# A change to a kernel

A Trainium2 kernel in Tile. Each change is traced through the code before it is run; then its result is given, and at the end why.

## The inputs

The reference program's inputs, by name, type and shape:

~~~text
x: float32 [64, 64, 256]
cond_1024: float32 [64, 256]
L0_cond_conv_b: float32 [256]
L0_cond_Wp: float32 [256, 128]
L0_cond_bp: float32 [128]
L0_cond_Ws: float32 [256, 64]
L0_cond_bs: float32 [64]
L0_cond_A_log: float32 [64]
L0_cond_dt_log: float32 [64]
L0_cond_Wo: float32 [64, 256]
L0_cond_bo: float32 [256]
L0_attn_query_proj: float32 [16, 16, 256]
L0_attn_key_proj: float32 [16, 16, 256]
L0_attn_value_proj: float32 [16, 64, 256]
L0_attn_output_proj: float32 [256, 16, 64]
L0_cond2_weight: float32 [256, 256]
L0_ffn_norm1_w: float32 [256]
L0_ffn_w1: float32 [1024, 256]
L0_ffn_act_scale: float32 [1]
L0_ffn_act_bias: float32 [1]
L0_ffn_norm2_w: float32 [1024]
L0_ffn_w2: float32 [256, 1024]
L1_cond_Wx: float32 [256, 256]
L1_cond_Wh: float32 [256, 256]
L1_cond_b: float32 [256]
L1_attn_W_in: float32 [256, 1024]
L1_attn_W_conv: float32 [512, 1, 4]
L1_attn_b_conv: float32 [512]
L1_attn_W_xproj: float32 [512, 48]
L1_attn_W_dt: float32 [16, 512]
L1_attn_b_dt: float32 [512]
L1_attn_A_log: float32 [512, 16]
L1_attn_D: float32 [512]
L1_attn_W_out: float32 [512, 256]
L1_cond2_W_router: float32 [8, 512]
L1_cond2_router_bias: float32 [8]
L1_cond2_s_w1: float32 [2, 512, 256]
L1_cond2_s_w3: float32 [2, 512, 256]
L1_cond2_s_w2: float32 [2, 256, 512]
L1_cond2_r_w1: float32 [8, 256, 256]
L1_cond2_r_w2: float32 [8, 256, 256]
L1_ffn_Wg: float32 [8, 256]
L1_ffn_W1: float32 [8, 704, 256]
L1_ffn_W2: float32 [8, 704, 256]
L1_ffn_W3: float32 [8, 256, 704]
~~~

## The kernel

This version passes the check below. Parts that the changes do not touch are left out, as marked.

~~~python
# ... lines 1 to 5 stand in the diff
from concourse import mybir
from concourse.bass import ts
from concourse.masks import make_identity
from concourse._compat import with_exitstack
F32 = mybir.dt.float32
BF16 = mybir.dt.bfloat16
AF = mybir.ActivationFunctionType
ALU = mybir.AluOpType
AX = mybir.AxisListType
PSUM = bass.MemoryType.PSUM
P = 128
B, L, D = 64, 64, 256
NT = B * L
CH = 512
NCH = NT // CH
KD = D // P
CB = CH // L
NTT = NT // P
EPS = 1e-8
MAGIC = 12582912.0
def setup(ctx, tc, a):
    nc = tc.nc
    g = SimpleNamespace(nc=nc, tc=tc, a=a)
    const = ctx.enter_context(tc.tile_pool(name="const", bufs=1))
    g.ident = const.tile([P, P], F32, name="ident")
    make_identity(nc, g.ident)
    g.identb = const.tile([P, P], BF16, name="identb")
    make_identity(nc, g.identb)
    g.xT = const.tile([P, KD, NT], F32, name="xT")
# ... lines 35 to 39 left out
def banks(g):
    stack = ExitStack()
    g.psum = stack.enter_context(g.tc.tile_pool(name="psum", bufs=4, space=PSUM))
    return stack.close
def bank(g, shape=(P, CH), dt=F32, tag="ps"):
    return g.psum.tile(list(shape), dt, tag=tag, name=tag)
def column(ap):
    return ap.unsqueeze(1)
def softplus(nc, z, t1, t2):
    nc.scalar.activation(t1, z, AF.Abs)
    nc.scalar.activation(t1, t1, AF.Exp, scale=-1.0)
    nc.vector.tensor_scalar(t2, t1, 1.0, None, ALU.add)
    nc.vector.scalar_tensor_tensor(t1, t2, 1.0, t1, ALU.subtract, ALU.subtract)
    nc.scalar.activation(t2, t2, AF.Ln)
    nc.vector.scalar_tensor_tensor(z, z, 0.0, t2, ALU.max, ALU.add)
    nc.vector.tensor_sub(z, z, t1)
def rsqrt(nc, v, r, t):
# ... lines 57 to 60 left out
    nc.vector.tensor_scalar(t, t, -0.5, 1.5, ALU.mult, ALU.add)
    nc.vector.tensor_mul(r, r, t)
def evict(nc, i, out, in_):
    if i % 2:
        nc.scalar.copy(out, in_)
    else:
        nc.vector.tensor_copy(out, in_)
def scan_weights(g, pool):
# ... lines 69 to 79 left out
    for h in range(2):
        r = slice(h * N, (h + 1) * N)
        nc.sync.dma_start(w.Wo[r, :], a["Wo"])
        for i, src in enumerate((a["bp"][0:N], a["bp"][N : 2 * N], a["bs"], a["A_log"], a["dt_log"])):
            nc.sync.dma_start(w.col[r, i : i + 1], column(src))
# ... lines 85 to 87 left out
def conditioned_scan(g, w, keep):
# ... lines 89 to 92 left out
    with tc.tile_pool(name="cv", bufs=1) as cvp:
        cv = cvp.tile([P, B, P], F32, name="cv")
        with tc.tile_pool(name="toeplitz", bufs=1) as tp:
# ... lines 96 to 98 left out
            for h in range(2):
                r = slice(h * L, (h + 1) * L)
                nc.sync.dma_start(
                    T[r], bass.AP(cp.tensor, cp.offset + h * P, [[D, L], [D, L], [1, P]])
                )
                nc.sync.dma_start(xl[r], a["x_back"][:, :, ts(h, P)])
            for i in range(P // 8):
                ps = bank(g, (P, 8, B), tag=("ps", "acc")[i % 2])
# ... lines 107 to 113 left out
        with tc.tile_pool(name="scan", bufs=1) as sp, tc.tile_pool(name="conv", bufs=2) as cp2:
# ... lines 115 to 125 left out
            nc.vector.tensor_scalar(small[:, 1:2], small[:, 0:1], -1.0, 1.0, ALU.mult, ALU.add)
            nc.vector.memset(dec, 0.0)
            nc.vector.tensor_scalar(dec[:, :, 1:], dec[:, :, 1:], small[:, 1:2], None, ALU.add)
# ... lines 129 to 184 left out
def attention(g, ws, wa, cs):
# ... lines 186 to 188 left out
    with tc.tile_pool(name="at1", bufs=1) as p1, tc.tile_pool(name="at2", bufs=2) as p2:
        for c in range(NCH):
# ... lines 191 to 252 left out
            def project():
                for k in range(KD):
# ... lines 255 to 259 left out
                    xc = g.xT[:, k, ts(c, CH)]
                    nc.vector.tensor_add(xc, xc, ps)
            got = scores(0)
            for pr in range(1, CB // 2):
                ahead = scores(pr)
                values(pr - 1, *got)
                got = ahead
# ... lines 267 to 292 left out
    ps = bank(g)
# ... lines 294 to 300 left out
def ffn0(g, w):
    nc, tc = g.nc, g.tc
    F = w.F
    NF = F // P
    TT = CH // P
    with (
        tc.tile_pool(name="f1", bufs=1) as p1,
        tc.tile_pool(name="f2", bufs=2) as p2,
    ):
# ... lines 310 to 319 left out
        ps = bank(g)
# ... lines 321 to 351 left out
        def front(c, v):
            xs = p2.tile([P, KD, CB, L], F32, name="xs")
# ... lines 354 to 361 left out
            for t in range(TT):
                b0 = c * CB + 2 * t
                ps = bank(g, (P, 2, D))
                for k in range(KD):
                    nc.tensor.matmul(ps[:, 0, :], xs2[:, k, ts(t, P)], w.Wc[:, k, :], start=(k == 0), stop=(k == KD - 1))
                for j in range(2):
                    pick = g.ident[:B, b0 + j : b0 + j + 1].to_broadcast([B, L])
                    nc.tensor.matmul(ps[ts(j, L), 1, :], pick, d, start=True, stop=True)
                dt = p2.tile([P, D], F32, name="dt")
                nc.scalar.copy(dt, ps[:, 1, :])
                nc.vector.tensor_mul(gm[:, t, :], ps[:, 0, :], dt)
            yield
            rs = row_stats(gm, D)
            yield
            q1, back1 = quantized(gm, rs, w.n1, m1, D)
            yield
            pt = bank(g, (P, KD, CH), BF16)
            for t in range(TT):
                for k in range(KD):
                    nc.tensor.transpose(pt[:, k, ts(t, P)], q1[:, t, ts(k, P)], g.identb)
            qT = p2.tile([P, KD, CH], BF16, name="qT")
            nc.vector.tensor_copy(qT, pt)
            v.h = p2.tile([P, TT, F], F32, name="h")
            for t in range(TT):
                h = v.h[:, t, :]
                for f in range(F // CH):
                    ps = bank(g)
# ... lines 389 to 392 left out
                nc.vector.tensor_scalar(h, h, w.act[:, 0:1], w.act[:, 1:2], ALU.mult, ALU.add)
                yield
            v.rs = row_stats(v.h, F)
        def back(c, v):
            q2, back2 = quantized(v.h, v.rs, w.n2, m2, F)
            po = [bank(g, tag="acc") for _ in range(KD)]
            yield
            for t in range(TT):
                pt = bank(g, (P, NF, P), BF16)
                for f in range(NF):
                    nc.tensor.transpose(pt[:, f, :], q2[:, t, ts(f, P)], g.identb)
                q2T = p2.tile([P, NF, P], BF16, name="q2T")
                nc.vector.tensor_copy(q2T, pt)
                ps = bank(g)
                for f in range(NF):
                    nc.tensor.matmul(ps[:, :D], q2T[:, f, :], w2q[:, f, :], start=(f == 0), stop=(f == NF - 1))
                o = p2.tile([P, D], F32, name="o")
                nc.scalar.activation(o, ps[:, :D], AF.Copy, scale=back2[:, t : t + 1])
                for k in range(KD):
                    nc.tensor.transpose(po[k][:, ts(t, P)], o[:, ts(k, P)], g.ident)
                yield
            for k in range(KD):
                xc = g.xT[:, k, ts(c, CH)]
                nc.vector.tensor_add(xc, xc, po[k])
        now = SimpleNamespace()
        for _ in front(0, now):
            pass
        for c in range(NCH):
            after = SimpleNamespace()
            pieces = front(c + 1, after) if c + 1 < NCH else iter(())
            next(pieces, None)
            for _ in back(c, now):
                next(pieces, None)
            for _ in pieces:
                pass
            now = after
# ... lines 429 to 438 left out
def rnn(g, w, hs):
    nc = g.nc
    xv = g.xT.rearrange("p k (b t) -> p k b t", t=L)
    for t in range(L):
        for o in range(KD):
            ps = bank(g, (P, B), tag=("ps", "acc")[o])
# ... lines 445 to 450 left out
def mamba_weights(g, pool):
    nc, a = g.nc, g.a
    w = SimpleNamespace()
    w.I = a["m_xproj"].shape[0]
    w.S = a["m_A_log"].shape[1]
    w.R = a["m_W_dt"].shape[0]
    w.NI = w.I // P
    w.Win = pool.tile([P, KD, 2 * w.I], F32, name="Win")
    nc.sync.dma_start(w.Win, a["m_W_in"].rearrange("(k p) n -> p k n", p=P))
    w.Wxp = pool.tile([P, w.NI, w.R + 2 * w.S], F32, name="Wxp")
# ... lines 461 to 463 left out
    w.Wout = pool.tile([P, w.NI, D], F32, name="mWout")
    nc.sync.dma_start(w.Wout, a["m_W_out"].rearrange("(k p) n -> p k n", p=P))
    w.taps = pool.tile([P, w.NI, 4], F32, name="taps")
    nc.sync.dma_start(w.taps, a["m_conv_w"].rearrange("(k p) n -> p k n", p=P))
    w.col = pool.tile([P, 3, w.NI], F32, name="mcol")
    for i, n in enumerate(("m_conv_b", "m_b_dt", "m_D")):
        nc.sync.dma_start(w.col[:, i, :], a[n].rearrange("(k p) -> p k", p=P))
    w.A = pool.tile([P, w.NI, w.S], F32, name="A")
    nc.sync.dma_start(w.A, a["m_A_log"].rearrange("(k p) n -> p k n", p=P))
    return w
def mamba(g, w, hs):
    nc, tc = g.nc, g.tc
    NI, S, R = w.NI, w.S, w.R
    W = R + 2 * S
    C0 = R + S
    assert C0 % 32 == 0 and S <= 32
    NB = 4
    PI = 2
    nc.scalar.activation(w.A, w.A, AF.Exp)
    nc.vector.tensor_scalar(w.A, w.A, -1.0, None, ALU.mult)
    hs2 = hs.rearrange("p k b t -> p k (b t)")
    seq = lambda t: t.rearrange("p (b l) -> p b l", l=L)
# ... lines 486 to 492 stand in the diff
        dAs = [pp.tile([P, PI, CB, L], F32, name=f"dA{i}") for i in range(2)]
        for t in dAs:
            nc.vector.memset(t[:, :, :, 0:1], 0.0)
        rows = 2 * 32 + S
        parts = [p1.tile([rows, CH], BF16, name=f"parts{i}") for i in range(2)]
        for t in parts:
            nc.gpsimd.memset(t, 0.0)
        pick = p1.tile([rows, S], BF16, name="pick")
        nc.gpsimd.memset(pick, 0.0)
        for i in range(3):
            r = slice(i * 32, i * 32 + S)
            nc.vector.tensor_copy(pick[r, :], g.identb[r, r])
        def head(c, v):
            tok = ts(c, CH)
            v.xc = p2.tile([P, NI, CH], F32, name="xc")
            v.delta = p2.tile([P, NI, CH], F32, name="delta")
            v.dx = p2.tile([P, NI, CH], F32, name="dx")
            v.dbc = p2.tile([W, CH], F32, name="dbc")
            v.parts = parts[c % 2]
            for i in range(NI):
                ps = one()
                for k in range(KD):
                    nc.tensor.matmul(ps, w.Win[:, k, ts(i, P)], hs2[:, k, tok], start=(k == 0), stop=(k == KD - 1))
                acc = v.xc[:, i, :]
                nc.scalar.activation(acc, ps, AF.Identity, bias=w.col[:, 0, i : i + 1], scale=w.taps[:, i, 3:4])
                for s in range(1, 4):
                    to = seq(acc)[:, :, s:]
                    nc.vector.scalar_tensor_tensor(
                        to, seq(ps)[:, :, : L - s], w.taps[:, i, 3 - s : 4 - s], to, ALU.mult, ALU.add
                    )
                yield
            nc.scalar.activation(v.xc, v.xc, AF.Silu)
            yield
            ps = one()
            for i in range(NI):
                nc.tensor.matmul(ps[:W, :], w.Wxp[:, i, :], v.xc[:, i, :], start=(i == 0), stop=(i == NI - 1))
            nc.scalar.copy(v.dbc, ps[:W, :])
# ... lines 530 to 542 stand in the diff
                nc.tensor.matmul(ps, w.Wdt[:, ts(i, P)], v.dbc[:R, :], start=True, stop=True)
                nc.scalar.activation(v.delta[:, i, :], ps, AF.Identity, bias=w.col[:, 1, i : i + 1])
                nc.scalar.activation(v.dx[:, i, :], v.delta[:, i, :], AF.Abs)
                yield
            t2 = p1.tile([P, NI, CH], F32, name="t2")
            nc.scalar.activation(v.dx, v.dx, AF.Exp, scale=-1.0)
            for i in range(NI):
                nc.vector.tensor_scalar(t2[:, i, :], v.dx[:, i, :], 1.0, None, ALU.add)
                nc.vector.scalar_tensor_tensor(v.dx[:, i, :], t2[:, i, :], 1.0, v.dx[:, i, :], ALU.subtract, ALU.subtract)
                yield
            nc.scalar.activation(t2, t2, AF.Ln)
            for i in range(NI):
                z = v.delta[:, i, :]
                nc.vector.scalar_tensor_tensor(z, z, 0.0, t2[:, i, :], ALU.max, ALU.add)
                nc.gpsimd.tensor_sub(z, z, v.dx[:, i, :])
                nc.gpsimd.tensor_mul(v.dx[:, i, :], z, v.xc[:, i, :])
                if i % 2:
                    yield
        def gates(c, v):
            v.sz = p1.tile([P, NI, CH], F32, name="sz")
            for i in range(NI):
# ... lines 564 to 581 stand in the diff
                    if n % NB == 0:
                        Bn = spread_b(now, n)
                    dA = dAs[step % 2]
                    step += 1
                    for i in range(PI):
# ... lines 587 to 601 stand in the diff
                                yp[i][:, t, :],
                                hb[:, i, ts(t, P)],
                                g.ident,
                                start=(n == 0 and t == 0),
                                stop=(n == S - 1 and t == CH // P - 1),
# ... lines 607 to 616 stand in the diff
                    nc.scalar.copy(yT, yp[i])
                    ps = one()
                    for t in range(CH // P):
                        nc.tensor.transpose(ps[:, ts(t, P)], yT[:, t, :], g.ident)
                    x = xc[:, i0 + i, :]
                    nc.vector.scalar_tensor_tensor(x, x, w.col[:, 2, i0 + i : i0 + i + 1], ps, ALU.mult, ALU.add)
                    nc.gpsimd.tensor_mul(x, x, now.sz[:, i0 + i, :])
            for _ in pieces:
                pass
            for k in range(KD):
                ps = one()
                for i in range(NI):
# ... lines 629 to 641 stand in the diff
    m = pool.tile([P, n], F32, name="m")
    rk = rank.unsqueeze(1).to_broadcast([P, n, NE])
    wide = lambda t: t.unsqueeze(2).to_broadcast([P, n, NE])
    for i, to in enumerate((first, second)):
# ... lines 646 to 671 stand in the diff
        nc.gpsimd.affine_select(
# ... lines 673 to 689 stand in the diff
            nc.vector.tensor_add(self.seen[:, t0 + t + 1, :], self.seen[:, t0 + t, :], both[:, t, :])
        ps = bank(self.g, (P, TT, NE))
        nc.tensor.matmul(ps, self.before, both, start=True, stop=False)
        nc.tensor.matmul(ps, self.ones, self.seen[:, t0 : t0 + TT, :], start=False, stop=True)
        at = work.tile([P, TT, NE], F32, name="at")
        nc.vector.tensor_tensor(at, ps, self.region.unsqueeze(1).to_broadcast([P, TT, NE]), ALU.add)
# ... lines 696 to 735 stand in the diff
            nk = REG // TR
            step = work.tile([P, NE, nk], F32, name="step")
            nc.gpsimd.iota(step, [[0, NE], [TR, nk]], base=0, channel_multiplier=0, allow_small_or_imprecise_dtypes=True)
            nc.vector.tensor_tensor(step, n.unsqueeze(2).to_broadcast([P, NE, nk]), step, ALU.is_gt)
            count = work.tile([P, NE], F32, name="count")
            nc.vector.tensor_reduce(count, step, AX.X, ALU.add)
            one = work.tile([P, NE], F32, name="one_e")
            nc.vector.memset(one, 1.0)
            end = work.tile([P, NE], F32, name="end")
            nc.vector.tensor_tensor_scan(end, one, count, 0.0, ALU.mult, ALU.add)
            begin = work.tile([P, NE], F32, name="begin")
            nc.vector.tensor_sub(begin, end, count)
            i = work.tile([P, NTL, NE], F32, name="i")
            nc.gpsimd.iota(i, [[1, NTL], [0, NE]], base=0, channel_multiplier=0, allow_small_or_imprecise_dtypes=True)
            e = work.tile([P, NTL, NE], F32, name="e")
            nc.gpsimd.iota(e, [[0, NTL], [1, NE]], base=0, channel_multiplier=0, allow_small_or_imprecise_dtypes=True)
            tall = lambda t: t.unsqueeze(1).to_broadcast([P, NTL, NE])
            inside = work.tile([P, NTL, NE], F32, name="inside")
            t = work.tile([P, NTL, NE], F32, name="t")
            nc.vector.tensor_tensor(inside, i, tall(begin), ALU.is_ge)
            nc.vector.tensor_tensor(t, i, tall(end), ALU.is_lt)
            nc.vector.tensor_mul(inside, inside, t)
            nc.vector.tensor_mul(e, e, inside)
            nc.vector.tensor_tensor(i, i, tall(begin), ALU.subtract)
            nc.vector.tensor_mul(i, i, inside)
            nc.vector.tensor_scalar(i, i, float(TR), None, ALU.mult)
            nc.vector.scalar_tensor_tensor(i, e, float(REG), i, ALU.mult, ALU.add)
# ... lines 763 to 785 stand in the diff
    for k in range(KD):
        nc.tensor.matmul(ps[:NE, :], W[:, k, :], x[:, k, :], start=(k == 0), stop=(k == KD - 1))
    s = work.tile([NE, CB, L], F32, name="sT")
    pb = ps[:NE, :].rearrange("e (b l) -> e b l", l=L)
    if bias is None:
        nc.scalar.copy(s, pb)
    else:
        nc.vector.tensor_tensor(s, pb, bias.unsqueeze(2).to_broadcast([NE, CB, L]), ALU.add)
        nc.scalar.activation(s, s, func)
    s2 = s.rearrange("e b l -> e (b l)")
    pt = bank(g, (P, TT, NE))
    for t in range(TT):
        nc.tensor.transpose(pt[:, t, :], s2[:, ts(t, P)], g.ident[:NE, :NE])
    return pt
class Experts:
# ... lines 801 to 818 stand in the diff
            for s in range(S):
                for k in range(KD):
# ... lines 821 to 835 stand in the diff
        for i in range(NTL):
            self.up(now)
            if i + 1 < NTL:
                turn(after)
            nxt = load(i + 2) if i + 2 < NTL else None
            down(now)
            now, after = after, nxt
def in_order(tc, ap, engines, most):
    ins, values = tc.nc.values_load_multi_w_load_instructions(
        ap,
        engines=engines,
        min_val=0,
        max_val=most,
        skip_runtime_bounds_check_because="the table's entries are made from counts and lie in these bounds",
    )
    for i in ins:
        tc.keep_in_program_order(i)
    return values[0]
class Gelu(Experts):
    def weights(self, v, e):
        nc, a = self.g.nc, self.g.a
        self.H = H = a["moe_r1"].shape[1] // NE
        v.w1 = self.pw.tile([P, KD, H], F32, name="r1")
        src = a["moe_r1"].rearrange("(k p) (e n) -> p k e n", p=P, e=NE)
        nc.sync.dma_start(v.w1, src[:, :, bass.ds(e, 1), :].rearrange("p k o n -> p k (o n)"))
        v.w2 = self.pw.tile([P, H // P, D], F32, name="r2")
        src = a["moe_r2"].rearrange("(e k p) d -> p e k d", p=P, e=NE)
        nc.sync.dma_start(v.w2, src[:, bass.ds(e, 1), :, :].rearrange("p o k d -> p (o k) d"))
    def up(self, v):
        nc = self.g.nc
        n = self.H // P
        ps = bank(self.g, (P, n, TR))
# ... lines 868 to 870 left out
        v.h = self.p2.tile([P, n, TR], F32, name="rh")
        nc.scalar.activation(v.h, ps, AF.Gelu)
    def parts(self, v, s):
        return [(v.h[:, j, ts(s, P)], v.w2[:, j, :]) for j in range(self.H // P)]
class Swiglu(Experts):
    def weights(self, v, e):
        nc, a, pool = self.g.nc, self.g.a, self.pw
# ... lines 878 to 881 left out
        F, R = full * P, HID - full * P
        for i, n in enumerate(("ffn1_W1", "ffn1_W2")):
            src = a[n][bass.ds(e, 1)].rearrange("o (k p) n -> p (o k) n", p=P)
            nc.sync.dma_start(v.w12[:, :, i * F : (i + 1) * F], src[:, :, :F])
            nc.sync.dma_start(v.w12[:, :, 2 * F + i * R : 2 * F + (i + 1) * R], src[:, :, F:])
        v.w3 = pool.tile([P, full + 1, D], F32, name="w3")
        src = a["ffn1_W3"][bass.ds(e, 1)]
        nc.sync.dma_start(v.w3[:, :full, :], src[:, :F].rearrange("o (k p) n -> p (o k) n", p=P))
        nc.sync.dma_start(v.w3[P // 2 :, full, :], src[:, F:].rearrange("o p n -> p (o n)"))
    def up(self, v):
        g, nc = self.g, self.g.nc
        full, H2 = self.full, P // 2
        v.h = self.p2.tile([P, full + 1, TR], F32, name="gh")
        for i in range(full + 1):
            ps = bank(g, (P, 2, TR))
            s = self.p3.tile([P, TR], F32, name="gs")
            if i < full:
# ... lines 899 to 903 left out
                nc.scalar.activation(s, ps[:, 0, :], AF.Silu)
                nc.vector.tensor_mul(v.h[:, i, :], s, ps[:, 1, :])
            else:
# ... lines 907 to 910 left out
                nc.scalar.activation(s[H2:, :], ps[:H2, 0, :], AF.Silu)
                nc.vector.tensor_mul(v.h[H2:, i, :], s[H2:, :], ps[H2:, 0, :])
    def parts(self, v, s):
        got = [(v.h[:, i, ts(s, P)], v.w3[:, i, :]) for i in range(self.full)]
        r = slice(P // 2, P)
        return got + [(v.h[r, self.full, ts(s, P)], v.w3[r, self.full, :])]
class Mixture:
    def __init__(self, g, pool, x):
# ... lines 919 to 925 stand in the diff
        nc.sync.dma_start(self.rb, a["moe_rb"].partition_broadcast(P))
        for n in ("s1", "s3", "s2"):
            src = a[f"moe_{n}"]
# ... lines 929 to 935 stand in the diff
        self.cond = pool.tile([NE, B], F32, name="rcond")
        nc.vector.tensor_copy(self.cond, ps[:NE, :B])
    def route(self, c, work):
# ... lines 939 to 956 stand in the diff
            nc.vector.tensor_mul(mine, s, masks[j])
            nc.vector.tensor_reduce(two[:, :, j], mine, AX.X, ALU.add)
        den = work.tile([P, TT], F32, name="den")
        big = work.tile([P, TT], F32, name="big")
        nc.vector.tensor_add(den, two[:, :, 0], two[:, :, 1])
        nc.vector.tensor_scalar(big, den, 1e-9, 0.25, ALU.is_gt, ALU.mult)
        nc.vector.tensor_scalar(den, den, 1e-9, None, ALU.add)
        nc.vector.reciprocal(den, den)
# ... lines 965 to 974 stand in the diff
        x = g.xT[:, :, ts(c, CH)]
        NS = self.s1.shape[2] // P
        h = hid.tile([P, NS, CH], F32, name="sh")
        for i in range(NS):
            ps = bank(g)
            for k in range(KD):
                nc.tensor.matmul(ps, self.s1[:, k, ts(i, P)], x[:, k, :], start=(k == 0), stop=(k == KD - 1))
            act = p3.tile([P, CH], F32, name="act")
            nc.scalar.activation(act, ps, AF.Silu)
            ps = bank(g)
            for k in range(KD):
                nc.tensor.matmul(ps, self.s3[:, k, ts(i, P)], x[:, k, :], start=(k == 0), stop=(k == KD - 1))
            nc.vector.tensor_mul(h[:, i, :], act, ps)
        for half in range(2):
            po = bank(g, (P, 2, D), tag="acc")
            for t in range(2):
                for i in range(NS):
                    nc.tensor.matmul(po[:, t, :], h[:, i, ts(half * 2 + t, P)], self.s2[:, i, :], start=(i == 0), stop=(i == NS - 1))
            nc.scalar.mul(out[:, ts(half, 2), :], po, 0.125)
    def combine(self, c, rows, work):
# ... lines 995 to 1012 stand in the diff
        x = work.tile([P, KD, CH], F32, name="x2T")
        for k in range(KD):
            ps = bank(g)
            for t in range(TT):
                nc.tensor.transpose(ps[:, ts(t, P)], rows[:, t, ts(k, P)], g.ident)
            nc.scalar.copy(x[:, k, :], ps)
        pt = scores(g, work, self.Wg, x)
        s = work.tile([P, TT, NE], F32, name="score")
# ... lines 1021 to 1071 stand in the diff
    kw = {"side": side} if side else {}
    return stack.enter_context(tc.tile_pool(name=name, bufs=1, **kw)), stack.close
@with_exitstack
def tile_adaln_attn_ffn_d2(ctx: ExitStack, tc: tile.TileContext, a: dict, out: bass.AP):
    g = setup(ctx, tc, a)
    close_banks = banks(g)
    p_mamba, close_mamba = scoped(tc, "w_mamba")
    p_mid, close_mid = scoped(tc, "w_mid")
    p_attn, close_attn = scoped(tc, "w_attn")
    w_scan = scan_weights(g, p_attn)
    cs = conditioned_scan(g, w_scan, p_attn)
    w_attn = attention_weights(g, p_attn)
# ... lines 1084 to 1090 stand in the diff
    p_hs, close_hs = scoped(tc, "hs", side="right")
    hs = p_hs.tile([P, KD, B, L], F32, name="hs")
    rnn(g, w_rnn, hs)
    close_mid()
    close_banks()
    mamba(g, w_mamba, hs)
# ... lines 1097 to 1099 left out
    mixtures(g, rows, out)
    close_banks()
def layout(np, i):
# ... lines 1103 to 1106 left out
    m = {
        "xT": x.reshape(NT, D).T,
# ... lines 1109 to 1149 left out
def kernel(**inputs):
    import numpy as _np
    import concourse.bacc as _bacc
    from concourse.bass_utils import run_bass_kernel_spmd as _run
# ... lines 1154 to 1160 left out
    out = nc.dram_tensor("out_dram", (D, NT), F32, kind="ExternalOutput").ap()
# ... lines 1162 to 1165 left out
~~~

## The check

Each version is built for the chip and then run in the instruction-level simulator with its race detector on. The run must end, and the outputs must be finite and agree with the reference within bounds. A version can fail by a data race, a semaphore race, a deadlock, NaN or inf, wrong values, a read of memory that it has not written, or a refusal by the build. The simulator fills memory that was never written with NaN and refuses most reads of bytes that still belong to an earlier tile. Tile gives a tile its slot at its first write; tiles of one tag take their slots in the order in which the code first writes them, while other ready work may be reordered; a deadlock over slots is found when the kernel is built.

## Change 1, to the kernel above

~~~diff
--- before.py
+++ after.py
@@ -1,5 +1,6 @@
 import math
 from contextlib import ExitStack
+from itertools import chain
 from types import SimpleNamespace
 import concourse.bass as bass
 import concourse.tile as tile
@@ -486,7 +487,7 @@
     with (
         tc.tile_pool(name="m1", bufs=1) as p1,
         tc.tile_pool(name="m2", bufs=2) as p2,
-        tc.tile_pool(name="m3", bufs=3) as p3,
+        tc.tile_pool(name="m6", bufs=6) as p6,
         tc.tile_pool(name="mps", bufs=1, space=PSUM) as pp,
     ):
         one = lambda: pp.tile([P, CH], F32, name="mp")
@@ -530,13 +531,13 @@
             v.B = tc.dram_tile((S, CH), F32, name=f"B{c}")
             nc.sync.dma_start(v.B, v.dbc[R : R + S, :])
             r = slice(C0, W)
-            low = p1.tile([W, 2, CH], F32, name="low")
+            low = p1.tile([W, CH], F32, name="low")
             mid = p1.tile([W, CH], BF16, name="mid")
             nc.scalar.copy(v.parts[32 : 32 + S, :], v.dbc[r, :])
-            nc.vector.tensor_sub(low[r, 0, :], v.dbc[r, :], v.parts[32 : 32 + S, :])
-            nc.scalar.copy(mid[r, :], low[r, 0, :])
+            nc.vector.tensor_sub(low[r, :], v.dbc[r, :], v.parts[32 : 32 + S, :])
+            nc.scalar.copy(mid[r, :], low[r, :])
             nc.scalar.copy(v.parts[0:S, :], mid[r, :])
-            nc.vector.tensor_sub(v.parts[64 : 64 + S, :], low[r, 0, :], mid[r, :])
+            nc.vector.tensor_sub(v.parts[64 : 64 + S, :], low[r, :], mid[r, :])
             yield
             for i in range(NI):
                 ps = one()
@@ -564,18 +565,25 @@
                 ps = one()
                 for k in range(KD):
                     nc.tensor.matmul(ps, w.Win[:, k, ts(NI + i, P)], hs2[:, k, ts(c, CH)], start=(k == 0), stop=(k == KD - 1))
-                nc.scalar.activation(v.sz[:, i, :], ps, AF.Silu)
+                nc.scalar.copy(v.sz[:, i, :], ps)
+                yield
+            nc.scalar.activation(v.sz, v.sz, AF.Silu)
         def spread_b(v, n):
-            t = p3.tile([P, NB, CH], F32, name="Bn")
+            t = p2.tile([P, NB, CH], F32, name="Bn")
             nc.sync.dma_start(t, v.B[n : n + NB, :].partition_broadcast(P))
+            return t
+        def spread_c(v, n):
+            t = pp.tile([P, CH], F32, name="cb")
+            nc.tensor.matmul(t, pick[:, n : n + 1].to_broadcast([rows, P]), v.parts, start=True, stop=True)
             return t
         now = SimpleNamespace()
         for _ in head(0, now):
             pass
+        cb = spread_c(now, 0)
         step = 0
         for c in range(NCH):
             after = SimpleNamespace()
-            pieces = head(c + 1, after) if c + 1 < NCH else iter(())
+            pieces = chain(gates(c, now), head(c + 1, after) if c + 1 < NCH else ())
             for i0 in range(0, NI, PI):
                 yp = [pp.tile([P, CH // P, P], F32, name=f"yp{i}") for i in range(PI)]
                 for n in range(S):
@@ -587,15 +595,17 @@
                         nc.scalar.activation(
                             dA[:, i, :, 1:], seq(now.delta[:, i0 + i, :])[:, :, 1:], AF.Exp, scale=w.A[:, i0 + i, n : n + 1]
                         )
-                    hb = p3.tile([P, PI, CH], F32, name="hb")
+                    hb = p6.tile([P, PI, CH], F32, name="hb")
                     nc.gpsimd.tensor_mul(
                         hb, now.dx[:, i0 : i0 + PI, :], Bn[:, n % NB, :].unsqueeze(1).to_broadcast([P, PI, CH])
                     )
-                    cb = pp.tile([P, CH], F32, name="cb")
-                    nc.tensor.matmul(cb, pick[:, n : n + 1].to_broadcast([rows, P]), now.parts, start=True, stop=True)
                     hf = hb.rearrange("p i t -> p (i t)")
-                    nc.vector.tensor_tensor_scan(hf, dA.rearrange("p i b l -> p (i b l)"), hf, 0.0, ALU.mult, ALU.add)
-                    nc.vector.tensor_tensor(hb, hb, cb.unsqueeze(1).to_broadcast([P, PI, CH]), ALU.mult)
+                    ins = nc.vector.tensor_tensor_scan(hf, dA.rearrange("p i b l -> p (i b l)"), hf, 0.0, ALU.mult, ALU.add)
+                    tc.stamp_issue_order_token(ins.ins, "state")
+                    ins = nc.vector.tensor_tensor(hb, hb, cb.unsqueeze(1).to_broadcast([P, PI, CH]), ALU.mult)
+                    tc.stamp_issue_order_token(ins.ins, "state")
+                    if n + 1 < S or i0 + PI < NI:
+                        cb = spread_c(now, (n + 1) % S)
                     for i in range(PI):
                         for t in range(CH // P):
                             nc.tensor.matmul(
@@ -607,10 +617,7 @@
                                 is_transpose=True,
                                 skip_group_check=True,
                             )
-                    if i0 == 0 and n == 2:
-                        gates(c, now)
-                    elif i0 or n > 3:
-                        next(pieces, None)
+                    next(pieces, None)
                 xc = now.xc
                 for i in range(PI):
                     yT = p2.tile([P, CH // P, P], F32, name="yT")
@@ -629,13 +636,15 @@
                     nc.tensor.matmul(ps, w.Wout[:, i, ts(k, P)], xc[:, i, :], start=(i == 0), stop=(i == NI - 1))
                 x = g.xT[:, k, ts(c, CH)]
                 nc.vector.tensor_add(x, x, ps)
+            if c + 1 < NCH:
+                cb = spread_c(after, 0)
             now = after
 NE = 8
 TT = CH // P
 TR = 256
 REG = NT
 NTL = (2 * NT + NE * (TR - 1)) // TR
-def top2_masks(g, pool, sel, rank, n):
+def top2_masks(g, pool, sel, rank, n, first_rank):
     nc = g.nc
     first = pool.tile([P, n, NE], F32, name="first")
     second = pool.tile([P, n, NE], F32, name="second")
@@ -646,26 +655,40 @@
         nc.vector.tensor_reduce(m, sel, AX.X, ALU.max)
         nc.vector.tensor_tensor(to, sel, wide(m), ALU.is_equal)
         nc.vector.tensor_tensor(to, to, rk, ALU.mult)
-        nc.vector.tensor_reduce(m, to, AX.X, ALU.max)
-        nc.vector.tensor_tensor(to, to, wide(m), ALU.is_equal)
+        r = m if i else first_rank
+        nc.vector.tensor_reduce(r, to, AX.X, ALU.max)
+        nc.vector.tensor_tensor(to, to, wide(r), ALU.is_equal)
         if i == 0:
             nc.vector.scalar_tensor_tensor(sel, first, -3e38, sel, ALU.mult, ALU.add)
     return first, second
-def regions(g, pool, name):
+WT, TOK, RANK, RW = D, D + 2, D + 3, D + 4
+def regions(g, pool):
     nc, tc = g.nc, g.tc
-    x = tc.dram_tile((NE * REG, D), F32, name=f"{name}_x")
-    n = 8
-    zero = pool.tile([P, D], F32, name="zero")
-    nc.gpsimd.memset(zero, 0.0)
-    for i in range(NE * REG // (P * n)):
-        nc.sync.dma_start(x[ts(i, P * n), :].rearrange("(p n) d -> p n d", n=n), zero.unsqueeze(1).to_broadcast([P, n, D]))
-    return x
+    n = 4
+    fill = pool.tile([P, n, RW], F32, name="fill")
+    nc.gpsimd.memset(fill, 0.0)
+    for i in range(0, P, TR // n):
+        nc.gpsimd.iota(
+            fill[i : i + TR // n, :, TOK],
+            [[2, n]],
+            base=2 * NT,
+            channel_multiplier=2 * n,
+            allow_small_or_imprecise_dtypes=True,
+        )
+    out = []
+    for name in ("moe", "ffn1"):
+        x = tc.dram_tile((NE * REG + TR, RW), F32, name=f"{name}_x")
+        for i in range(NE * REG // (P * n)):
+            nc.sync.dma_start(x[ts(i, P * n), :].rearrange("(p n) d -> p n d", n=n), fill)
+        nc.sync.dma_start(x[NE * REG :, :].rearrange("(p n) d -> p n d", n=n), fill[: TR // n])
+        out.append(x)
+    return out
 class Routing:
     def __init__(self, g, pool, x, name):
         nc = g.nc
         self.g, self.x, self.name = g, x, name
-        self.sent = []
-        self.y = g.tc.dram_tile((NTL * TR, D), F32, name=f"{name}_y")
+        self.sent, self.made = [], []
+        self.y = g.tc.dram_tile((2 * NT + 2 * TR, D), F32, name=f"{name}_y")
         self.before = pool.tile([P, P], BF16, name="before")
         self.ones = pool.tile([P, P], BF16, name="onesb")
         nc.gpsimd.memset(self.ones, 1.0)
@@ -673,17 +696,22 @@
             out=self.before, in_=self.ones, compare_op=ALU.is_gt, fill=0.0, base=0, pattern=[[1, P]], channel_multiplier=-1
         )
         self.region = pool.tile([P, NE], F32, name="region")
+        self.rank = pool.tile([P, NE], F32, name="rank")
         for e in range(NE):
             nc.gpsimd.memset(self.region[:, e : e + 1], float(e * REG))
+            nc.gpsimd.memset(self.rank[:, e : e + 1], float(NE - e))
+        self.number = pool.tile([P, NTT], F32, name="number")
+        nc.gpsimd.iota(
+            self.number, [[2 * P, NTT]], base=0, channel_multiplier=2, allow_small_or_imprecise_dtypes=True
+        )
         self.seen = pool.tile([P, NTT + 1, NE], BF16, name="seen")
         nc.gpsimd.memset(self.seen[:, 0, :], 0.0)
-        self.rowx = pool.tile([P, 2, NTT], mybir.dt.int32, name="rowx")
-        self.rowy = pool.tile([P, 2, NTT], mybir.dt.int32, name="rowy")
-        self.rowf = pool.tile([P, 2, NTT], F32, name="rowf")
-        self.chose = pool.tile([P, 2, NTT, NE], BF16, name="chose")
-    def place(self, c, masks, work):
+        self.row = pool.tile([P, 2, NTT], mybir.dt.int32, name="row")
+    def choose(self, c, sel, rows, work):
         nc = self.g.nc
         t0 = c * TT
+        masks = top2_masks(self.g, work, sel, self.rank, TT, rows[:, :, RANK])
+        nc.vector.tensor_copy(rows[:, :, TOK], self.number[:, ts(c, TT)])
         both = work.tile([P, TT, NE], BF16, name="both")
         nc.vector.tensor_add(both, *masks)
         for t in range(TT):
@@ -696,40 +724,48 @@
         mine = work.tile([P, 2, TT, NE], F32, name="mine2")
         for j in range(2):
             nc.vector.tensor_mul(mine[:, j], at, masks[j])
-            nc.gpsimd.tensor_copy(self.chose[:, j, ts(c, TT), :], masks[j])
-        nc.vector.tensor_reduce(self.rowf[:, :, ts(c, TT)], mine, AX.X, ALU.add)
-        nc.vector.tensor_copy(self.rowx[:, :, ts(c, TT)], self.rowf[:, :, ts(c, TT)])
+        rowf = work.tile([P, 2, TT], F32, name="rowf")
+        nc.vector.tensor_reduce(rowf, mine, AX.X, ALU.add)
+        nc.vector.tensor_copy(self.row[:, :, ts(c, TT)], rowf)
+        return masks
+    def free(self, i, name, done):
+        tc = self.g.tc
+        name = f"{self.name}_{name}"
+        tc.declare_no_dep(i, group=name, reason="each row has one writer")
+        tc.add_to_no_dep_group(name, i)
+        tc.stamp_issue_order_token(i, name)
+        done.append(i)
+    def after(self, i, done):
+        info = mybir.DependencyInfo(mybir.DependencyClass.Sync, mybir.DependencyReason.DATA)
+        for s in done:
+            self.g.tc.add_manual_dep(i, s.name, info, reason="reads what all of them wrote")
     def send(self, c, rows):
-        tc = self.g.tc
         for t in range(TT):
             for j in range(2):
-                to = self.rowx[:, j, c * TT + t : c * TT + t + 1]
+                to = self.row[:, j, c * TT + t : c * TT + t + 1]
                 i = self.g.nc.gpsimd.indirect_dma_start(
                     out=self.x, out_offset=bass.IndirectOffsetOnAxis(ap=to, axis=0), in_=rows[:, t, :], in_offset=None
-                ).ins
-                tc.declare_no_dep(i, group=self.name, reason="each token has rows of its own")
-                tc.add_to_no_dep_group(self.name, i)
-                tc.stamp_issue_order_token(i, self.name)
-                self.sent.append(i)
+                )
+                self.free(i.ins, "in", self.sent)
     def read(self, out, row):
-        tc = self.g.tc
-        i = self.g.nc.sync.dma_start(out, self.x[bass.ds(row, TR), :].rearrange("(s p) d -> p s d", p=P)).ins
-        info = mybir.DependencyInfo(mybir.DependencyClass.Sync, mybir.DependencyReason.DATA)
-        for s in self.sent:
-            tc.add_manual_dep(i, s.name, info, reason="reads what all of them wrote")
+        i = self.g.nc.sync.dma_start(out, self.x[bass.ds(row, TR), :].rearrange("(s p) d -> p s d", p=P))
+        self.after(i.ins, self.sent)
+    def give(self, to, y):
+        i = self.g.nc.gpsimd.indirect_dma_start(
+            out=self.y, out_offset=bass.IndirectOffsetOnAxis(ap=to, axis=0), in_=y, in_offset=None
+        )
+        self.free(i.ins, "out", self.made)
     def fetch(self, c, rows):
-        for t in range(TT):
-            for j in range(2):
-                of = self.rowy[:, j, c * TT + t : c * TT + t + 1]
-                self.g.nc.gpsimd.indirect_dma_start(
-                    out=rows[:, t, j, :], out_offset=None, in_=self.y, in_offset=bass.IndirectOffsetOnAxis(ap=of, axis=0)
-                )
+        src = self.y[c * 2 * CH : (c + 1) * 2 * CH, :].rearrange("(t p j) d -> p t j d", p=P, j=2)
+        i = self.g.nc.sync.dma_start(rows, src)
+        self.after(i.ins, self.made)
     def tiles(self, pool):
         nc = self.g.nc
         I32 = mybir.dt.int32
         ps = bank(self.g, (P, NE))
         nc.tensor.matmul(ps, self.ones, self.seen[:, NTT, :], start=True, stop=True)
         out = pool.tile([P, 2, NTL], I32, name="tiles")
+        rank = pool.tile([P, NTL], F32, name="tile_rank")
         with self.g.tc.tile_pool(name=f"{self.name}_table", bufs=1) as work:
             n = work.tile([P, NE], F32, name="n_e")
             nc.vector.tensor_copy(n, ps)
@@ -763,23 +799,13 @@
             both = work.tile([P, 2, NTL], F32, name="tilesf")
             nc.vector.tensor_reduce(both[:, 0, :], e, AX.X, ALU.add)
             nc.vector.tensor_reduce(both[:, 1, :], i, AX.X, ALU.add)
+            nc.vector.tensor_scalar(rank, both[:, 0, :], -1.0, float(NE), ALU.mult, ALU.add)
+            spare = work.tile([P, NTL], F32, name="spare")
+            nc.vector.tensor_reduce(spare, inside, AX.X, ALU.add)
+            nc.vector.tensor_scalar(spare, spare, -float(NE * REG), float(NE * REG), ALU.mult, ALU.add)
+            nc.vector.tensor_add(both[:, 1, :], both[:, 1, :], spare)
             nc.vector.tensor_copy(out, both)
-            move = work.tile([P, NE], F32, name="move")
-            nc.vector.scalar_tensor_tensor(move, begin, float(TR), self.region, ALU.mult, ALU.subtract)
-            by = work.tile([P, 2, NTT, NE], F32, name="by")
-            nc.vector.tensor_tensor(
-                by, self.chose, move.unsqueeze(1).unsqueeze(1).to_broadcast([P, 2, NTT, NE]), ALU.mult
-            )
-            rowf = work.tile([P, 2, NTT], F32, name="rowyf")
-            nc.vector.tensor_reduce(rowf, by, AX.X, ALU.add)
-            nc.vector.tensor_add(rowf, rowf, self.rowf)
-            nc.vector.tensor_copy(self.rowy, rowf)
-        return out
-def ranks(g, pool):
-    rank = pool.tile([P, NE], F32, name="rank")
-    for e in range(NE):
-        g.nc.gpsimd.memset(rank[:, e : e + 1], float(NE - e))
-    return rank
+        return out, rank
 def scores(g, work, W, x, bias=None, func=None):
     nc = g.nc
     ps = bank(g)
@@ -801,18 +827,19 @@
     def __init__(self, g, routing, pools):
         self.g, self.routing = g, routing
         self.p2, self.p3, self.pw = pools
-    def run(self, table):
+    def run(self, tables):
         g, nc = self.g, self.g.nc
         S = TR // P
+        table, rank = tables
         def load(i):
             v = SimpleNamespace()
             SP = mybir.EngineType.SP
-            v.y = self.routing.y[ts(i, TR), :].rearrange("(s p) d -> p s d", p=P)
             e = in_order(g.tc, table[0:1, 0, i : i + 1], [SP], NE - 1)
-            row = in_order(g.tc, table[0:1, 1, i : i + 1], [SP], NE * REG - TR)
+            row = in_order(g.tc, table[0:1, 1, i : i + 1], [SP], NE * REG)
             self.weights(v, e)
-            v.x = self.pw.tile([P, S, D], F32, name="gx")
+            v.x = self.pw.tile([P, S, RW], F32, name="gx")
             self.routing.read(v.x, row)
+            v.rank = rank[:, i : i + 1]
             return v
         def turn(v):
             ps = bank(g, (P, KD, TR))
@@ -821,15 +848,23 @@
                     nc.tensor.transpose(ps[:, k, ts(s, P)], v.x[:, s, ts(k, P)], g.ident)
             v.xT = self.p2.tile([P, KD, TR], F32, name="gxT")
             nc.vector.tensor_copy(v.xT, ps)
+            pick = self.p2.tile([P, S, 2], F32, name="pick")
+            nc.vector.tensor_scalar(pick[:, :, 0], v.x[:, :, RANK], v.rank, None, ALU.is_equal)
+            nc.vector.tensor_scalar(pick[:, :, 1], v.x[:, :, RANK], v.rank, None, ALU.not_equal)
+            v.to = self.p2.tile([P, S], mybir.dt.int32, name="to")
+            nc.vector.tensor_add(v.to, v.x[:, :, TOK], pick[:, :, 1])
+            nc.vector.tensor_mul(pick, pick, v.x[:, :, WT : WT + 2])
+            v.wt = self.p2.tile([P, S], F32, name="wt")
+            nc.vector.tensor_reduce(v.wt, pick, AX.X, ALU.add)
         def down(v):
             po = bank(g, (P, S, D), tag="acc")
+            y = self.p2.tile([P, S, D], F32, name="gy")
             for s in range(S):
                 parts = self.parts(v, s)
                 for i, (h, w) in enumerate(parts):
                     nc.tensor.matmul(po[:, s, :], h, w, start=(i == 0), stop=(i == len(parts) - 1))
-            y = self.p2.tile([P, S, D], F32, name="gy")
-            nc.scalar.copy(y, po)
-            nc.scalar.dma_start(v.y, y)
+                nc.scalar.mul(y[:, s, :], po[:, s, :], v.wt[:, s : s + 1])
+                self.routing.give(v.to[:, s : s + 1], y[:, s, :])
         now = load(0)
         turn(now)
         after = load(1)
@@ -919,7 +954,6 @@
         nc, a = g.nc, g.a
         self.g = g
         self.routing = Routing(g, pool, x, "moe")
-        self.rank = ranks(g, pool)
         self.Wr = pool.tile([P, 2 * KD, NE], F32, name="Wr")
         nc.sync.dma_start(self.Wr, a["moe_WrT"].rearrange("(k p) n -> p k n", p=P))
         self.rb = pool.tile([P, NE], F32, name="rbias")
@@ -929,7 +963,6 @@
             t = pool.tile([P, src.shape[0] // P, src.shape[1]], F32, name=f"moe_{n}")
             nc.sync.dma_start(t, src.rearrange("(k p) n -> p k n", p=P))
             setattr(self, n, t)
-        self.weight = pool.tile([P, NTT, 2], F32, name="rweight")
         ps = bank(g)
         for k in range(KD):
             nc.tensor.matmul(ps[:NE, :B], self.Wr[:, KD + k, :], g.condT[:, k, :], start=(k == 0), stop=(k == KD - 1))
@@ -939,18 +972,18 @@
         g, nc = self.g, self.g.nc
         x = g.xT[:, :, ts(c, CH)]
         pt = scores(g, work, self.Wr[:, :KD, :], x, self.cond[:, ts(c, CB)], AF.Sigmoid)
-        rows = work.tile([P, TT, D], F32, name="rows")
+        rows = work.tile([P, TT, RW], F32, name="rows")
         for half in range(2):
             ps = bank(g, (P, 2, D))
             for t in range(2):
                 for k in range(KD):
                     nc.tensor.transpose(ps[:, t, ts(k, P)], x[:, k, ts(half * 2 + t, P)], g.ident)
-            nc.scalar.copy(rows[:, ts(half, 2), :], ps)
+            nc.scalar.copy(rows[:, ts(half, 2), :D], ps)
         s = work.tile([P, TT, NE], F32, name="score")
         sel = work.tile([P, TT, NE], F32, name="gsel")
         nc.vector.tensor_copy(s, pt)
         nc.vector.tensor_tensor(sel, s, self.rb.unsqueeze(1).to_broadcast([P, TT, NE]), ALU.add)
-        masks = top2_masks(g, work, sel, self.rank, TT)
+        masks = self.routing.choose(c, sel, rows, work)
         two = work.tile([P, TT, 2], F32, name="two")
         for j in range(2):
             mine = work.tile([P, TT, NE], F32, name="mine")
@@ -965,10 +998,8 @@
         nc.vector.tensor_mul(den, den, big)
         nc.vector.tensor_scalar(big, big, -0.5, 0.125, ALU.mult, ALU.add)
         wide = lambda t: t.unsqueeze(2).to_broadcast([P, TT, 2])
-        wt = self.weight[:, ts(c, TT), :]
-        nc.vector.tensor_tensor(wt, two, wide(den), ALU.mult)
-        nc.vector.tensor_tensor(wt, wt, wide(big), ALU.add)
-        self.routing.place(c, masks, work)
+        nc.vector.tensor_tensor(two, two, wide(den), ALU.mult)
+        nc.vector.tensor_tensor(rows[:, :, WT : WT + 2], two, wide(big), ALU.add)
         self.routing.send(c, rows)
     def shared(self, c, out, hid, p3):
         g, nc = self.g, self.g.nc
@@ -995,18 +1026,14 @@
         nc = self.g.nc
         got = work.tile([P, TT, 2, D], F32, name="rows2")
         self.routing.fetch(c, got)
-        for t in range(TT):
-            for j in range(2):
-                wt = self.weight[:, c * TT + t, j : j + 1]
-                nc.vector.scalar_tensor_tensor(rows[:, t, :], got[:, t, j, :], wt, rows[:, t, :], ALU.mult, ALU.add)
+        for j in range(2):
+            nc.vector.tensor_add(rows, rows, got[:, :, j, :])
 class Gate:
     def __init__(self, g, pool, x):
         nc = g.nc
         self.g = g
         self.Wg = pool.tile([P, KD, NE], F32, name="Wg")
         nc.sync.dma_start(self.Wg, g.a["ffn1_WgT"].rearrange("(k p) n -> p k n", p=P))
-        self.rank = ranks(g, pool)
-        self.weight = pool.tile([P, NTT, 2], F32, name="weight")
         self.routing = Routing(g, pool, x, "ffn1")
     def chunk(self, c, rows, work):
         g, nc = self.g, self.g.nc
@@ -1021,51 +1048,53 @@
         sel = work.tile([P, TT, NE], F32, name="gsel")
         nc.vector.tensor_copy(s, pt)
         nc.vector.tensor_copy(sel, s)
-        masks = top2_masks(g, work, sel, self.rank, TT)
+        masks = self.routing.choose(c, sel, rows, work)
         for j in range(2):
             mine = work.tile([P, TT, NE], F32, name="mine")
             nc.vector.tensor_mul(mine, s, masks[j])
-            nc.vector.tensor_reduce(self.weight[:, ts(c, TT), j], mine, AX.X, ALU.add)
-        self.routing.place(c, masks, work)
+            nc.vector.tensor_reduce(rows[:, :, WT + j], mine, AX.X, ALU.add)
         self.routing.send(c, rows)
-def mixtures(g, x, out):
+def mixtures(g, xs, out):
     nc, tc = g.nc, g.tc
     with ExitStack() as ctx:
         pool = lambda name, bufs: ctx.enter_context(tc.tile_pool(name=name, bufs=bufs))
         p1 = pool("e1", 1)
-        gate = Gate(g, p1, x)
+        gate = Gate(g, p1, xs[1])
         with ExitStack() as first:
             pool1 = lambda name, bufs: first.enter_context(tc.tile_pool(name=name, bufs=bufs))
             q1, q2, q3, qw = pool1("q1", 1), pool1("q2", 2), pool1("q3", 3), pool1("qw", 3)
-            mix = Mixture(g, q1, x)
-            rows = q1.tile([P, NTT, D], F32, name="x2")
+            mix = Mixture(g, q1, xs[0])
+            rows = q1.tile([P, NTT, RW], F32, name="x2")
             for c in range(NCH):
                 mix.route(c, q2)
             for c in range(NCH // 2):
-                mix.shared(c, rows[:, ts(c, TT), :], q1, q3)
+                mix.shared(c, rows[:, ts(c, TT), :D], q1, q3)
             Gelu(g, mix.routing, (q2, q3, qw)).run(mix.routing.tiles(q1))
             for c in range(NCH):
                 if c < NCH // 2:
-                    mix.shared(NCH // 2 + c, rows[:, ts(NCH // 2 + c, TT), :], q1, q3)
-                r = rows[:, ts(c, TT), :]
-                mix.combine(c, r, q2)
-                gate.chunk(c, r, q2)
+                    mix.shared(NCH // 2 + c, rows[:, ts(NCH // 2 + c, TT), :D], q1, q3)
+                mix.combine(c, rows[:, ts(c, TT), :D], q2)
+                gate.chunk(c, rows[:, ts(c, TT), :], q2)
         p2, p3, pw = pool("g2", 2), pool("g3", 3), pool("gw", 3)
         Swiglu(g, gate.routing, (p2, p3, pw)).run(gate.routing.tiles(p1))
         for c in range(NCH):
-            rows = p2.tile([P, TT, 2, D], F32, name="rows3")
+            rows = p3.tile([P, TT, 2, D], F32, name="rows3")
             gate.routing.fetch(c, rows)
-            po = [bank(g, tag="acc") for _ in range(KD)]
-            for t in range(TT):
-                o = p3.tile([P, D], F32, name="go")
-                wt = gate.weight[:, c * TT + t, :]
-                nc.vector.tensor_scalar(o, rows[:, t, 0, :], wt[:, 0:1], None, ALU.mult)
-                nc.vector.scalar_tensor_tensor(o, rows[:, t, 1, :], wt[:, 1:2], o, ALU.mult, ALU.add)
-                for k in range(KD):
-                    nc.tensor.transpose(po[k][:, ts(t, P)], o[:, ts(k, P)], g.ident)
             for k in range(KD):
+                po = bank(g, tag="acc")
+                for t in range(TT):
+                    for j in range(2):
+                        nc.tensor.matmul(
+                            po[:, ts(t, P)],
+                            rows[:, t, j, ts(k, P)],
+                            g.ident,
+                            start=(t == 0 and j == 0),
+                            stop=(t == TT - 1 and j == 1),
+                            is_transpose=True,
+                            skip_group_check=True,
+                        )
                 xc = g.xT[:, k, ts(c, CH)]
-                nc.vector.tensor_add(xc, xc, po[k])
+                nc.vector.tensor_add(xc, xc, po)
                 nc.sync.dma_start(out[ts(k, P), ts(c, CH)], xc)
 def scoped(tc, name, side=None):
     stack = ExitStack()
@@ -1084,7 +1113,7 @@
     w_ffn0 = ffn0_weights(g, p_mid)
     w_rnn = rnn_weights(g, p_mid)
     w_mamba = mamba_weights(g, p_mamba)
-    rows = regions(g, p_mamba, "routed")
+    rows = regions(g, p_mamba)
     attention(g, w_scan, w_attn, cs)
     close_attn()
     ffn0(g, w_ffn0)
~~~

### Trace

1. The diff, hunk by hunk.
- Import of `chain`.
- SBUF pool `m3` (bufs 3) becomes `m6` (bufs 6).
- `low` shrinks from [W, 2, CH] to [W, CH].
- `gates` becomes a generator: copy per i, one Silu over `v.sz` at the end. `Bn` moves to `p2`. `spread_c` allocates PSUM tag `cb` (bufs 1) one step ahead. `pieces` chains `gates` and `head`.
- `hb` goes to `p6`; order tokens on the scan and the multiply; `cb` for n+1 issued after the multiply.
- `next(pieces, None)` on every step.
- `cb` for the next chunk at chunk end; `top2_masks` writes `first_rank`.
- `regions` builds two DRAM tables [NE*REG+TR, 260] from `fill`; `Routing.y` becomes [8704, D].
- `rank`, `number`, `row`; `place` becomes `choose`.
- `give` scatters into `y`; `fetch` becomes a plain DMA with manual dependencies.
- `tiles` returns `rank` and points spare tiles at row NE*REG.
- `load` reads 260 columns; `turn` forms `to` and `wt`; `down` scales and scatters.
- `Mixture` and `Gate` lose `rank` and `weight`; `rows` widen to 260; `combine` adds.
- The final loop accumulates transposes of both choices in `po`.

2. Mamba SBUF, per partition. `hb` is 4 KiB: 3 slots become 6, +12 KiB. `Bn` is 8 KiB: 3 slots become 2, -8 KiB. `low` gives -2 KiB. `fill` is 4160 bytes against 1024 for `zero`. Net about +5 KiB; the total cannot be formed.

3. Mamba PSUM. `mp` 1 bank, two `dA` of 2*8*64*4 = 4096 bytes, 4 banks, `yp0`, `yp1`, `cb`: 8 banks, the same tags as before.

4. Can the early `cb` deadlock on its one slot? The new `spread_c(now, (n + 1) % S)` is written after `tensor_tensor(hb, hb, cb...)`, the only reader of the old `cb`. Trip n=0 reads the `cb` made before the loop. Trip n = S-1 with i0=0 makes row 0 for the next group. The last trip of a chunk makes none; `spread_c(after, 0)` follows the drained `pieces`, so `after.parts` is written. The tokens follow program order and add no backward edge.

5. Is `now.sz` complete at its first read? `gates` yields NI times; call NI+1 runs the Silu and enters `head`. The first read, `tensor_mul(x, x, now.sz...)`, comes after S calls. S and NI are not printed; S <= 32 and `C0 % 32 == 0`. The read is safe if S >= NI+1, as with S=16 and NI=4. `sz` has one slot, and its readers for chunk c precede the next `gates`.

6. `Bn` with 2 slots: each tile serves four consecutive n, read by `gpsimd.tensor_mul` in order, so the third tile waits only on earlier readers.

7. `fill`. `TR // n` = 64, so two iotas, on partitions 0-63 and 64-127, into column TOK=258, after a memset on the same engine; Tile tracks that write-after-write. Value: 8192 + 8p + 2j. If p counts from the slice start, table row r carries 8192 + 2(r mod 256), top value 8702. If p were absolute, the second half would reach 9214, past the 8704 rows of `y`. The Trainium skill does not say how iota counts its channel; the split into halves fits the relative count only. Table fill: 64 DMAs of 512 rows cover 32768 rows, and `fill[:64]` covers the last 256.

8. Who writes the four new columns before `send`? In `route`: `:D` by the scalar copies, RANK by `tensor_reduce(r, ...)` with `r = first_rank` at i=0, TOK in `choose`, WT:WT+2 by the last `tensor_tensor`. In `gate.chunk`: the same on `x2`, with `rows[:, :, WT + j]` from the reduce. All 260 columns are written. `number` = 2p + 256t' = twice the token, exact in fp32.

9. `turn`. For a real row in its first-choice expert, RANK equals NE-e, `pick` = (1, 0), `to` = 2*token, `wt` = first weight. In its second expert, `to` = 2*token+1 and the second weight. Pad rows hold RANK 0 and tile ranks run 1..8, so `to` = 8193 + 2(r mod 256), at most 8703, weight 0. An int32 output from fp32 inputs on VectorE is exact below 2^24. `to` and `wt` have 2 slots: `turn(after)` for tile i+2 follows `down` of tile i, their last reader.

10. Unique indices within one scatter? The Trainium skill, "DMA: Bandwidth & Descriptors", requires unique destination indices in one indirect DMA. One `give` covers rows row + s*128 + p; row is a multiple of 256, so the pad indices differ, and real tokens appear once per expert.

11. Across scatters, pad rows of different tiles write the same rows 8193..8703 of `y`. NTL = 10232 // 256 = 39, and at least the 8 expert tails hold pads. These scatters are released from each other by `declare_no_dep(i, group=name, ...)`, whose reason "each row has one writer" is false for pad rows. The same page states that two DMAs on one queue are not ordered. Is anything else ordering them? `y` has 2 slots, so `give` of tile i+2 follows `scalar.mul`, which waits for `give` of tile i to release `gy`. Tiles i and i+1 have no such chain. Real collisions: two consecutive spare tiles both read row 32768 and write identical indices; an expert tail followed by a spare tile, likewise. Tiles used are sum of ceil(n_e/256), about 32 + 4 = 36 per routing, leaving about 3 consecutive spare tiles. So adjacent scatters write the same bytes of `y`, zeros in both, with no wait between them. The rows are never read, so values are safe; the two writes remain unordered. Whether the detector honours the declaration or checks the actual indices is not printed.

12. `fetch` reads rows c*1024..c*1024+1023, last 7168..8191; each has exactly one writer, and `after(i.ins, self.made)` waits on all 78 scatters. No unwritten row is read. `read` at row 32768 ends at 33024, the table size, and the bound is `NE * REG`.

13. `down`: `scalar.mul` reads `po[:, 0, :]` while s=1 matmuls target the same bank; Tile serializes same-bank pairs of two engines. `start` at s=1 clears bits only.

14. Final loop. The Trainium skill, "PSUM — Partial Sum Buffer", says only 1- and 2-byte transposes never accumulate, and an fp32 transpose sets its bits. `start` at t=0, j=0 clears the bank; each j=0 overwrites, each j=1 adds. `rows3` grows from 16 to 24 KiB, after the `q` pools close.

15. Weighing. Steps 4 to 14 leave values correct. Unseen risks are space (step 2) and the iota count (step 7). The one fault shown by printed lines is step 11: neighbouring `give` scatters write the same dump rows with ordering waived. It needs only two adjacent tiles with pads at a common position, which the spare tiles supply. The forecast is a data race on `moe_y`, met in the Gelu expert loop; a pass follows if the declaration silences the detector.

Verdict before the run: it fails with a data race (chance of passing: 42 in 100).

### Result

The version failed with a data race.

~~~text
RaceCondition: Single-core race (core 0)
WRITE(moe_y_11576) without proper synchronization with prior op WRITE(moe_y_11576) that updates DMASW6_49 to 272, but this WRITE only waited on DMASW6_49 >= 256. Both are SDMA packets (numbered per (queue, engine) ring, over the whole run, in the order their producers registered them): prior is packet #134 on SWDGE queue 0 (qPoolDynamic) engine 8; current is packet #136 on SWDGE queue 0 (qPoolDynamic) engine 8: same ring (engine 8), but no packet from #134 up to (not including) #136 carries DMB or WB, and a bit on the later packet itself orders nothing before it. Remedy: DMB or WB on the earli [cut]
Prior Instruction I-14668 :  PL DMACopy wait:S[Activation_49]>=1475 out=[dt.float32@moe_y_11576_set:[[256, 8704], [1, 256]]] in=[dt.float32@gy_14662_set:[[512, 128], [1, 256]], dt.int32@to_14596_set:[[2, 128], [1, 1]], R[Pool_last_index_14666]] queue=qPoolDynamic mode=Copy oob_is_err=True cce_op=AluOpType.bypass single_packet=False ant_dge_precooked=False  update:S[DMASW6_49]+=16
Current Instruction I-14716 :  PL DMACopy wait:S[Activation_49]>=1478 out=[dt.float32@moe_y_11576_set:[[256, 8704], [1, 256]]] in=[dt.float32@gy_14710_set:[[512, 128], [1, 256]], dt.int32@to_14644_set:[[2, 128], [1, 1]], R[Pool_last_index_14714]] queue=qPoolDynamic mode=Copy oob_is_err=True cce_op=AluOpType.bypass single_packet=False ant_dge_precooked=False  update:S[DMASW0_49]+=16
~~~

## Trying a fix

Step 11 found it: I-14668 and I-14716 are `give` scatters into `moe_y_11576`, packets #134 and #136, matching one half of adjacent tiles. The remedy text is cut. A repair must make "each row has one writer" true, so each tile gets its own dump rows.

~~~diff
--- before.py
+++ after.py
@@ -689,5 +689,5 @@
         self.g, self.x, self.name = g, x, name
         self.sent, self.made = [], []
-        self.y = g.tc.dram_tile((2 * NT + 2 * TR, D), F32, name=f"{name}_y")
+        self.y = g.tc.dram_tile((2 * NT + 2 * TR * NTL, D), F32, name=f"{name}_y")
         self.before = pool.tile([P, P], BF16, name="before")
         self.ones = pool.tile([P, P], BF16, name="onesb")
@@ -841,4 +841,5 @@
             self.routing.read(v.x, row)
             v.rank = rank[:, i : i + 1]
+            v.dump = float(2 * TR * i)
             return v
         def turn(v):
@@ -853,7 +854,9 @@
             nc.vector.tensor_scalar(pick[:, :, 1], v.x[:, :, RANK], v.rank, None, ALU.not_equal)
             v.to = self.p2.tile([P, S], mybir.dt.int32, name="to")
-            nc.vector.tensor_add(v.to, v.x[:, :, TOK], pick[:, :, 1])
+            v.wt = self.p2.tile([P, S], F32, name="wt")
+            nc.vector.tensor_scalar(v.wt, v.x[:, :, RANK], 0.0, v.dump, ALU.is_equal, ALU.mult)
+            nc.vector.tensor_add(v.wt, v.wt, pick[:, :, 1])
+            nc.vector.tensor_add(v.to, v.x[:, :, TOK], v.wt)
             nc.vector.tensor_mul(pick, pick, v.x[:, :, WT : WT + 2])
-            v.wt = self.p2.tile([P, S], F32, name="wt")
             nc.vector.tensor_reduce(v.wt, pick, AX.X, ALU.add)
         def down(v):
~~~

Only pad rows have RANK 0, so tile i moves them by 512*i. The highest index is 8703 + 38*512 = 28159, inside 28160 rows, and fp32 holds it exactly. Real rows keep their places. `wt` serves as scratch before its reduce, so SBUF does not grow; each `y` takes about 28.8 MB of DRAM. A fault after the Gelu loop may still have been hidden, which is the main risk. Chance of passing: 83 in 100.

The patched version passed the check.

The pass confirms that scatters of adjacent tiles may stay unordered once each tile's pads have rows of their own; the patched version was not run on a chip. It cures the fault: the reason given to `declare_no_dep` is now true of pad rows too. No ordering is added between the scatters; the price is `y` growing from 8704 to 28160 rows per routing, and two more VectorE instructions in each `turn`. The try's "must" is too strong: a wait between the scatters of adjacent tiles would also order the two writes. `send` needs no mending: no two of its scatters write the same row of `x`.

## Why change 1 failed

The deciding rule comes from the Trainium skill, "DMA: Bandwidth & Descriptors": a later write on one ring is not ordered after an earlier one, so two scatters that nothing else orders may skip a wait only if their rows differ, padding included. Before the change, `down` wrote `v.y`, the block `ts(i, TR)` of `y`, which belonged to tile i alone, pads included.

By the code, `fetch` reads only rows below 8192, so this overlap would leave a chip's outputs unharmed (not run).

The trace in hindsight. Step 11 decided it. One claim in it is too strong: "at least the 8 expert tails hold pads" fails for an expert whose count is a multiple of 256, and the code fixes only the total, 39*256 - 8192 = 1792 pad rows per routing.

Its "about 3 consecutive spare tiles" was an estimate resting on routing data, and the message does not say whether the pair are spare tiles or expert tails. The doubt whether `declare_no_dep` silences the detector is settled: it does not. The patched version keeps the mamba changes and the iotas. That settles space (step 2) and `now.sz` with unprinted S and NI (step 5) for the simulator, and it fits the relative iota count guessed in step 7, under which the tiles' pad ranges are disjoint. No second fault showed.

To carry over. When scatters are released from ordering on the claim of one writer per row, compute the destination of padding rows as well as real rows, across all scatters that can be in flight together. Dump rows shared by scatters with neither a wait nor an explicit drain between them are a race even if nothing reads them.
